# A change to a kernel

A Trainium2 kernel in raw Bass. Each change is traced through the code before it is run; then its result is given, and at the end why.

## The inputs

From the reference program:

~~~python
kernel_name = 'mk_sandwich_d1_jaxref_r8_0d0db9'
~~~

The reference program's inputs, by name, type and shape:

~~~text
L0_attn_x: float32 [4, 1024, 128]
L0_attn_segment_pos: int32 [8, 512]
L0_attn_a_param: float32 [128]
L0_attn_ig_w: float32 [8, 16, 16]
L0_attn_ig_b: float32 [8, 16]
L0_attn_ag_w: float32 [8, 16, 16]
L0_attn_ag_b: float32 [8, 16]
L0_ffn_gate_w: float32 [8, 128]
L0_ffn_expert_bias: float32 [8]
L0_ffn_w_up: float32 [8, 176, 128]
L0_ffn_w_down: float32 [8, 128, 176]
L0_ffn_shared_w_up: float32 [176, 128]
L0_ffn_shared_w_down: float32 [128, 176]
~~~

## The kernel

This version passes the check below. Parts that the changes do not touch are left out, as marked.

~~~python
from contextlib import ExitStack
import concourse.bass as bass
from concourse import mybir
ALU = mybir.AluOpType
ACT = mybir.ActivationFunctionType
AX = mybir.AxisListType
F32 = mybir.dt.float32
BF16 = mybir.dt.bfloat16
P = 128
LN_EPS = 1e-5
MULT_FLOOR = 1e-7
PREFIX_FLOOR = 1e-7
LN_PREFIX_FLOOR = -16.11809565095832
RGLRU_C = 8.0
def sandwich_kernel(nc, x, a_param, ig_w, ig_b, ag_w, ag_b, gate_w, expert_bias,
                    w_up, w_down, shared_up, shared_down, out):
    B, T, D = x.shape
    H, BW, _ = ig_w.shape
    E, HID, _ = w_up.shape
    TOK = B * T
    NT = TOK // P
    GT = 4
    GW = GT * P
    NG = TOK // GW
    GPB = NG // B
    HT = E * HID // P
    SH = HID // 2
    NUP = HT + 2
    assert D == P and E * HID % P == 0 and NG == B * GPB and T == GPB * GW
    DOWN = []
# ... lines 31 to 33 left out
            if lo < hi:
                DOWN.append((j, e, lo, hi))
    NBLK = len(DOWN)
    CHUNKS = [(0, 4), (4, 8), (8, HT), (HT, NUP)]
    POOL_SQ = (1, 3, 5, 9, HT, HT + 1)
    NPOOL = len(POOL_SQ)
    NPOOL_E = sum(k < HT for k in POOL_SQ)
    x_dram = x.rearrange("b (c p) d -> p (b c) d", p=P)
    out_dram = out.rearrange("b (c p) d -> p (b c) d", p=P)
    with ExitStack() as ctx:
        def sb(name, shape, dt=F32):
            return ctx.enter_context(nc.sbuf_tensor(name, shape, dt))
        def ps(name, shape, dt=F32):
            return ctx.enter_context(nc.psum_tensor(name, shape, dt))
        def sem(name):
            return ctx.enter_context(nc.semaphore(name))
        psT = ps("psT", [P, GT, P])
        psF = ps("psF", [P, 512])
# ... lines 52 to 55 left out
        wgx = sb("wgx", [P, P])
        wga = sb("wga", [P, P])
        gate_nat = sb("gate_nat", [E, P])
        gateT = sb("gateT", [P, E])
        ebias = sb("ebias", [P, E])
        rank = sb("rank", [P, E])
        gw_nat = sb("gw_nat", [P, 2, BW])
        head = sb("head", [P, H])
        cols = sb("cols", [P, 16])
# ... lines 65 to 72 left out
        x_tok = sb("x_tok", [P, NT, P])
# ... lines 74 to 81 left out
        x3T = sb("x3T", [P, 2, GW])
        x3b = sb("x3b", [P, 2, GW], BF16)
        gb = sb("gb", [P, 2, HT, GW], BF16)
        hs = sb("hs", [SH, 2, 2, GW])
        zs = sb("zs", [P, 2, E, P], BF16)
        fs = sb("fs", [P, 2, GT, P])
        ob = sb("ob", [P, 2, GT, P])
        st = sb("st", [P, NT, 6])
# ... lines 90 to 92 left out
        nmr = sb("nmr", [P, 4, NT])
        kk = sb("kk", [P, NT])
        er = sb("er", [P, GT, E])
        rt = sb("rt", [P, 12, GT, E])
        rm = sb("rm", [P, 4, GT])
        w2 = sb("w2", [P, NT, E])
        laf = la[:, :, :].rearrange("p b (g n) -> p (b g) n", n=GW)
        zeroc, epsc, igb, agb, apar, sp4, sp8 = (cols[:, i:i + 1] for i in range(7))
        spt = cols[:, 7:12]
        s_x = [sem(f"s_xload{g}") for g in range(NG)]
        s_wg0 = sem("s_wg0")
        s_gates = sem("s_gates")
# ... lines 105 to 113 left out
        s_sp = sem("s_sp")
        s_spd = sem("s_spd")
# ... lines 116 to 118 left out
        s_dv = sem("s_dv")
        s_rv = sem("s_rv")
# ... lines 121 to 123 left out
        s_nm = [sem(f"s_nm{k}") for k in range(4)]
        s_xn = sem("s_xn")
        s_xn3 = sem("s_xn3")
# ... lines 127 to 143 left out
        s_x3p = sem("s_x3p")
        s_x3 = sem("s_x3")
        s_x3b = sem("s_x3b")
        s_rt = sem("s_rlog")
        s_er = sem("s_er")
        s_w = sem("s_w")
        s_up = sem("s_up")
        s_relu = sem("s_relu")
        s_sqd = sem("s_sqd")
        s_sqp = sem("s_sqp")
        s_down = sem("s_down")
        s_zs = sem("s_zs")
        s_f = sem("s_f")
        s_fe = sem("s_fe")
        s_y = sem("s_y")
        s_kk = sem("s_kk")
        s_wgb = sem("s_wgb")
        s_o2 = sem("s_o2")
        s_out = [sem(f"s_out{k}") for k in range(2)]
        block = ctx.enter_context(nc.Block())
        def tiles(g):
            return slice(g * GT, (g + 1) * GT)
        PREP = [("up", 0, 4), ("up", 4, 8), ("up", 8, HT), ("down", 0, 4), ("down", 4, 8),
                ("down", 8, HT), ("small", 0, 5)]
        @block.sync
        def _(sp):
            for g in range(NG):
                sp.dma_start(x_tok[:, tiles(g), :], x_dram[:, tiles(g), :]).then_inc(s_x[g], 16)
            for g in range(NG):
                sp.wait_ge(s_o2, g + 1)
                sp.dma_start(out_dram[:, tiles(g), :], ob[:, g % 2, :, :]).then_inc(s_out[g % 2], 16)
            for k in range(2):
                sp.wait_ge(s_out[k], 16 * NG // 2)
        @block.gpsimd
        def _(pool):
# ... lines 179 to 191 left out
            def normalise(k, g, done):
                pool.wait_ge(s_nm[k], g + 1)
                for i in range(GT):
                    t = g * GT + i
                    last = nc.gpsimd.tensor_scalar(xn_tok[:, g % 2, i, :], x_tok[:, t, :], rstd[:, k, t:t + 1],
                                                   nmr[:, k, t:t + 1], ALU.mult, ALU.add)
                last.then_inc(done, 1)
# ... lines 199 to 207 left out
                if hi < P:
                    nc.gpsimd.affine_select(out=wdT[:, n, :], in_=wdT[:, n, :], compare_op=ALU.is_ge, fill=0.0,
                                            base=hi - 1, pattern=[[0, P]], channel_multiplier=-1).then_inc(s_wm, 1)
            for g in range(NG):
                pool.wait_ge(s_u, g + 1)
                pool.wait_ge(s_m, g + 1)
                nc.gpsimd.tensor_tensor(gx[:, g, :], gx[:, g, :], mu[:, g, :], ALU.mult).then_inc(s_n, 1)
            def squares(g, i):
                for k in range(*CHUNKS[i]):
                    if k not in POOL_SQ:
                        continue
                    pool.wait_ge(s_relu, NUP * g + k + 1)
                    v = gb[:, g % 2, k, :] if k < HT else hs[:, g % 2, k - HT, :]
                    nc.gpsimd.tensor_tensor(v, v, v, ALU.mult).then_inc(s_sqp, 1)
            for g in range(-2, NG + 1):
                for i in range(GT):
                    if i == 2 and g + 2 < NG:
                        if g + 2 >= 2:
                            pool.wait_ge(s_x3p, g + 1)
                        normalise(2, g + 2, s_xn3)
                    if -1 <= g < NG - 1:
                        squares(g + 1, i)
                    if i == 3 and g >= 1:
                        d = g - 1
                        pool.wait_ge(s_y, d + 1)
                        if d >= 2:
                            pool.wait_ge(s_out[d % 2], 16 * (d // 2))
                        nc.gpsimd.tensor_tensor(ob[:, d % 2, :, :], fs[:, d % 2, :, :], x_tok[:, tiles(d), :],
                                                ALU.add).then_inc(s_o2, 1)
        @block.scalar
        def _(act):
# ... lines 239 to 254 left out
            def inv_std(k, g):
                act.wait_ge(s_st[k], g + 1)
                nc.scalar.activation(lnv[:, k, tiles(g)], mv[:, k, tiles(g), 1], ACT.Ln, bias=epsc).then_inc(s_ln, 1)
                lncount[0] += 1
                act.wait_ge(s_ln, lncount[0])
                nc.scalar.activation(rstd[:, k, tiles(g)], lnv[:, k, tiles(g)], ACT.Exp,
                                     scale=-0.5).then_inc(s_r[k], 1)
            def copy_xT(g):
                act.wait_ge(s_xp, g + 1)
                nc.scalar.copy(xT[:, g, :], psU[:, g % 2, :]).then_inc(s_xT, 1)
            act.wait_ge(s_const, 1)
            act.wait_ge(s_gates, 16 * 5)
            nc.scalar.activation(spt[:, 0:1], apar, ACT.Abs).then_inc(s_sp, 1)
            act.wait_ge(s_sp, 1)
            nc.scalar.activation(spt[:, 1:2], spt[:, 0:1], ACT.Exp, scale=-1.0).then_inc(s_sp, 1)
            act.wait_ge(s_spd, 1)
            nc.scalar.activation(spt[:, 3:4], spt[:, 2:3], ACT.Ln).then_inc(s_sp, 1)
            for g in range(NG):
                inv_std(0, g)
            act.wait_ge(s_spd, 6)
            nc.scalar.preload_act_table_set("exp_and_others")
            copy_xT(0)
            for g in range(NG):
                if g + 1 < NG:
                    copy_xT(g + 1)
                act.wait_ge(s_z, g + 1)
                zx = psZ[:, g % 2, 0:4, :].rearrange("p e d -> p (e d)")
                za = psZ[:, g % 2, 4:8, :].rearrange("p e d -> p (e d)")
                nc.scalar.activation(laf[:, g, :], za, ACT.Tanh, bias=agb, scale=0.5).then_inc(s_ta, 1)
                nc.scalar.activation(gx[:, g, :], zx, ACT.Tanh, bias=igb, scale=0.5).then_inc(s_t, 1)
                act.wait_ge(s_ta, g + 1)
                nc.scalar.activation(mu[:, g, :], laf[:, g, :], ACT.Exp, bias=sp8, scale=sp8).then_inc(s_a2, 1)
            for g in range(NG):
                act.wait_ge(s_ym, g + 1)
                nc.scalar.activation(mu[:, g, :], mu[:, g, :], ACT.Sqrt, scale=-0.25).then_inc(s_m, 1)
            nc.scalar.preload_act_table_set("natural_log_exp_and_others")
            def ratio(b):
                act.wait_ge(s_lq, b + 1)
                nc.scalar.activation(qs[:, b, 1:T], qs[:, b, 1:T], ACT.Exp).then_inc(s_q, 1)
            def relu(g, k):
                n = NUP * g + k
                act.wait_ge(s_up, n + 1)
                if g >= 2 and k == 0:
                    act.wait_ge(s_down, GT * (g - 1))
                if g >= 2 and k == HT:
                    act.wait_ge(s_f, GT * (g - 1))
                if k < HT:
                    nc.scalar.activation(gb[:, g % 2, k, :], psU[:, n % 2, :], ACT.Relu).then_inc(s_relu, 1)
                else:
                    nc.scalar.activation(hs[:, g % 2, k - HT, :], psU[0:SH, n % 2, :], ACT.Relu).then_inc(s_relu, 1)
            ratio(0)
            for g in range(-2, NG + 1):
                for i in range(GT):
                    t = GT * g + i
                    c, d = g + 2, g - 1
                    ups = list(range(*CHUNKS[i])) if -1 <= g < NG - 1 else []
                    if i == 1 and c < NG:
                        inv_std(1, c)
                    if i == 2 and c < NG:
                        inv_std(2, c)
                    if i == 3 and c < NG:
                        act.wait_ge(s_x3p, c + 1)
                        if c >= 2:
                            act.wait_ge(s_up, NUP * (c - 1))
                        flat = psT[:, :, :].rearrange("p t d -> p (t d)")
                        nc.scalar.copy(x3T[:, c % 2, :], flat).then_inc(s_x3, 1)
                        nc.scalar.copy(x3b[:, c % 2, :], flat).then_inc(s_x3b, 1)
                    for k in ups[:2]:
                        relu(g + 1, k)
                    if i == 1 and d >= 0:
                        inv_std(3, d)
                    for k in ups[2:]:
                        relu(g + 1, k)
                    if i == 2 and d >= 0:
                        act.wait_ge(s_kk, d + 1)
                        for ii in range(GT):
                            u = d * GT + ii
                            v = fs[:, d % 2, ii, :]
                            last = nc.scalar.activation(v, v, ACT.Identity, bias=kk[:, u:u + 1],
                                                        scale=rstd[:, 3, u:u + 1])
                        last.then_inc(s_y, 1)
                    if 1 <= t <= NT:
                        u = t - 1
                        act.wait_ge(s_f, u + 1)
                        if u >= 2 * GT and u % GT == 0:
                            act.wait_ge(s_o2, u // GT - 1)
                        nc.scalar.copy(fs[:, (u // GT) % 2, u % GT, :], psF[:, 0:P]).then_inc(s_fe, 1)
                    if i == 3 and c < NG:
                        act.wait_ge(s_rt, c + 1)
                        if c >= 1:
                            act.wait_ge(s_w, c)
                        nc.scalar.activation(er[:, :, :], psT[:, :, 0:E], ACT.Exp, scale=-1.0).then_inc(s_er, 1)
                    if i == 0 and 0 <= g + 1 and g % 2 == 1 and (g + 3) // 2 < B:
                        ratio((g + 3) // 2)
        @block.tensor
        def _(pe):
            def prepare(n):
                kind, lo, hi = PREP[n]
                if n >= 2:
                    pe.wait_ge(s_we, n - 1)
                dst = psT if n % 2 == 0 else psF[:, :].rearrange("p (t d) -> p t d", d=P)
                if kind == "up":
                    pe.wait_ge(s_wup, 16)
                    for j in range(lo, hi):
                        last = nc.tensor.transpose(dst[:, j - lo, :], wup_nat[:, j, :], ident[:, :])
                elif kind == "down":
                    pe.wait_ge(s_wdn, 16)
                    for j in range(lo, hi):
                        last = nc.tensor.transpose(dst[:, j - lo, :], wdn_nat[:, j * P:(j + 1) * P], ident[:, :])
                else:
                    pe.wait_ge(s_wsh, 32)
                    pe.wait_ge(s_wrt, 32)
                    for c in range(2):
                        nc.tensor.transpose(dst[:, c, 0:SH], sup_nat[:, c, :], ident[0:SH, 0:SH])
                        nc.tensor.transpose(dst[0:SH, 2 + c, :], sdn_nat[:, c * SH:(c + 1) * SH], ident[:, :])
                    last = nc.tensor.transpose(dst[:, 0, SH:SH + E], gate_nat[:, :], ident[0:E, 0:E])
                last.then_inc(s_wt, 1)
# ... lines 372 to 379 left out
            def transpose_x(g):
                pe.wait_ge(s_xn, g + 1)
                if g >= 2:
                    pe.wait_ge(s_xT, g - 1)
                for i in range(GT):
                    last = nc.tensor.transpose(psU[:, g % 2, i * P:(i + 1) * P], xn_tok[:, g % 2, i, :], ident[:, :])
                last.then_inc(s_xp, 1)
            pe.wait_ge(s_id, 1)
            transpose_x(0)
            pe.wait_ge(s_wgb, 2)
            for g in range(NG):
                if g + 1 < NG:
                    transpose_x(g + 1)
                if g < len(PREP):
                    prepare(g)
                gates(g)
            def up(g, k):
                n = NUP * g + k
                if k == 0:
                    pe.wait_ge(s_x3b, g + 1)
                if n >= 2:
                    pe.wait_ge(s_relu, n - 1)
                else:
                    pe.wait_ge(s_xT, NG)
                if k < HT:
                    nc.tensor.matmul(psU[:, n % 2, :], wupT[:, k, :], x3b[:, g % 2, :],
                                     start=True, stop=True).then_inc(s_up, 1)
                else:
                    nc.tensor.matmul(psU[0:SH, n % 2, :], supT[:, k - HT, :], x3T[:, g % 2, :],
                                     start=True, stop=True).then_inc(s_up, 1)
# ... lines 410 to 433 left out
            def total(t):
                g, i = divmod(t, GT)
                if i == 0:
                    pe.wait_ge(s_sqp, NPOOL * (g + 1))
                pe.wait_ge(s_zs, t + 1)
                if t >= 1:
                    pe.wait_ge(s_fe, t)
                for e in range(E):
                    nc.tensor.matmul(psF[:, 0:P], identb[:, :], zs[:, t % 2, e, :], start=e == 0, stop=False)
                for c in range(2):
                    last = nc.tensor.matmul(psF[:, 0:P], hs[:, g % 2, c, i * P:(i + 1) * P], sdnT[:, c, :],
                                            start=False, stop=c == 1)
                last.then_inc(s_f, 1)
            n_masked = sum((lo > 0) + (hi < P) for _, _, lo, hi in DOWN)
            pe.wait_ge(s_idb, 1)
            pe.wait_ge(s_we, len(PREP))
            for g in range(-2, NG + 1):
                for i in range(GT):
                    t = GT * g + i
                    c = g + 2
                    ups = list(range(*CHUNKS[i])) if -1 <= g < NG - 1 else []
                    if i == 0 and c < NG:
                        pe.wait_ge(s_h, c + 1)
                        if c >= 1:
                            pe.wait_ge(s_er, c)
                        for ii in range(GT):
                            last = nc.tensor.transpose(psT[:, ii, :], hT[:, c % 2, ii * P:(ii + 1) * P], ident[:, :])
                        last.then_inc(s_hp, 1)
                    for k in ups[:2]:
                        up(g + 1, k)
                    if 0 <= t < NT:
                        down(t)
                    for k in ups[2:]:
                        up(g + 1, k)
                    if 1 <= t <= NT:
                        total(t - 1)
                    if i == 2 and c < NG:
                        pe.wait_ge(s_xn3, c + 1)
                        pe.wait_ge(s_x2, c + 1)
                        for ii in range(GT):
                            last = nc.tensor.transpose(psT[:, ii, :], xn_tok[:, c % 2, ii, :], ident[:, :])
                        last.then_inc(s_x3p, 1)
                    if i == 3 and c < NG:
                        pe.wait_ge(s_x3b, c + 1)
                        for ii in range(GT):
                            last = nc.tensor.matmul(psT[:, ii, 0:E], x3T[:, c % 2, ii * P:(ii + 1) * P],
                                                    gateT[:, :], start=True, stop=True)
                        last.then_inc(s_rt, 1)
        @block.vector
        def _(dve):
            stc = [0]
            def bn(k, g, src):
                for i in range(GT):
                    last = nc.vector.bn_stats(st[:, g * GT + i, :], src(i))
                last.then_inc(s_dv, 1)
                stc[0] += 1
            def aggregate(k, g):
                dve.wait_ge(s_dv, stc[0])
                for i in range(GT):
                    last = nc.vector.bn_aggr(mv[:, k, g * GT + i, :], st[:, g * GT + i, :])
                last.then_inc(s_st[k], 1)
            def statistics(k, g, src):
                bn(k, g, src)
                aggregate(k, g)
            def neg_mean(k, g):
                dve.wait_ge(s_r[k], g + 1)
                return nc.vector.scalar_tensor_tensor(out=nmr[:, k, tiles(g)], in0=mv[:, k, tiles(g), 0], scalar=-1.0,
                                                      in1=rstd[:, k, tiles(g)], op0=ALU.mult, op1=ALU.mult
                                                      ).then_inc(s_nm[k], 1)
            nc.vector.memset(zeroc, 0.0)
            nc.vector.memset(epsc, LN_EPS).then_inc(s_const, 1)
            nc.vector.memset(qs[:, :, 0:1], 0.0)
            nc.vector.memset(Ls[:, :, 0:1], -LN_PREFIX_FLOOR)
            dve.wait_ge(s_id, 1)
            nc.vector.tensor_copy(identb[:, :], ident[:, :]).then_inc(s_idb, 1)
            dve.wait_ge(s_gates, 16 * 5)
            dve.wait_ge(s_wg0, 3)
            for n, w in enumerate((wgx, wga)):
                nc.vector.tensor_tensor(w[:, :].rearrange("p (h j) -> p h j", h=H),
                                        gw_nat[:, n, :].unsqueeze(1).broadcast_to([P, H, BW]),
                                        head[:, :].unsqueeze(2).broadcast_to([P, H, BW]), ALU.mult).then_inc(s_wgb, 1)
            dve.wait_ge(s_sp, 2)
            nc.vector.tensor_scalar(spt[:, 2:3], spt[:, 1:2], 1.0, None, ALU.add).then_inc(s_spd, 1)
            dve.wait_ge(s_sp, 3)
            nc.vector.scalar_tensor_tensor(out=spt[:, 4:5], in0=apar, scalar=0.0, in1=spt[:, 3:4],
                                           op0=ALU.max, op1=ALU.add).then_inc(s_spd, 1)
            dve.wait_ge(s_spd, 2)
            nc.vector.tensor_scalar(sp4, spt[:, 4:5], -RGLRU_C / 2, None, ALU.mult).then_inc(s_spd, 1)
            nc.vector.tensor_scalar(sp8, spt[:, 4:5], -RGLRU_C, None, ALU.mult).then_inc(s_spd, 1)
            nc.vector.tensor_scalar(igb, igb, 0.5, None, ALU.mult).then_inc(s_spd, 1)
            nc.vector.tensor_scalar(agb, agb, 0.5, None, ALU.mult).then_inc(s_spd, 1)
            for g in range(NG):
                dve.wait_ge(s_x[g], 16)
                statistics(0, g, lambda i: x_tok[:, g * GT + i, :])
                if g >= 1:
                    neg_mean(0, g - 1)
            neg_mean(0, NG - 1)
            def evacuate(n):
                kind, lo, hi = PREP[n]
                dve.wait_ge(s_wt, n + 1)
                src = psT if n % 2 == 0 else psF[:, :].rearrange("p (t d) -> p t d", d=P)
                if kind == "up":
                    nc.vector.tensor_copy(wupT[:, lo:hi, :], src[:, 0:hi - lo, :]).then_inc(s_we, 1)
                elif kind == "down":
                    for m, (j, e, _, _) in enumerate(DOWN):
# ... lines 539 to 545 left out
            def prefix(b):
                dve.wait_ge(s_la, GPB * (b + 1))
                nc.vector.tensor_tensor_scan(Ls[:, b, 1:T], la[:, b, 0:T - 1], zeroc.broadcast_to([P, T - 1]),
                                             -LN_PREFIX_FLOOR, ALU.add, ALU.max).then_inc(s_L, 1)
                dve.wait_ge(s_L, b + 1)
                nc.vector.scalar_tensor_tensor(out=qs[:, b, 1:T], in0=Ls[:, b, 0:T - 1], scalar=-1.0,
                                               in1=la[:, b, 0:T - 1], op0=ALU.mult, op1=ALU.max).then_inc(s_lq, 1)
            dve.wait_ge(s_spd, 6)
            for g in range(NG):
                dve.wait_ge(s_t, g + 1)
                nc.vector.scalar_tensor_tensor(out=gx[:, g, :], in0=gx[:, g, :], scalar=1.0, in1=xT[:, g, :],
                                               op0=ALU.add, op1=ALU.mult).then_inc(s_u, 1)
                if g < len(PREP):
                    evacuate(g)
# ... lines 560 to 565 left out
            def scan(c):
                b, half = divmod(c, GPB)
                dve.wait_ge(s_q, b + 1)
                dve.wait_ge(s_n, c + 1)
                if half:
                    dve.wait_ge(s_h, c)
                if c >= 2:
                    dve.wait_ge(s_hp, c - 1)
                nc.vector.tensor_tensor_scan(hT[:, c % 2, :], qs[:, b, half * GW:(half + 1) * GW], gx[:, c, :],
                                             hT[:, (c - 1) % 2, GW - 1:GW] if half else 0.0,
                                             ALU.mult, ALU.add).then_inc(s_h, 1)
            def squares(g, i):
                for k in range(*CHUNKS[i]):
                    if k in POOL_SQ:
                        continue
                    dve.wait_ge(s_relu, NUP * g + k + 1)
                    v = gb[:, g % 2, k, :]
                    nc.vector.tensor_tensor(v, v, v, ALU.mult).then_inc(s_sqd, 1)
            rtc = [0]
            def link(ins):
                rtc[0] += 1
                ins.then_inc(s_rv, 1)
                dve.wait_ge(s_rv, rtc[0])
            def router(g):
                def R(n):
                    return rt[:, n, :, :]
                def over_e(v):
                    return v.unsqueeze(2).broadcast_to([P, GT, E])
                def over_t(v):
                    return v.unsqueeze(1).broadcast_to([P, GT, E])
                tt = nc.vector.tensor_tensor
                dve.wait_ge(s_er, g + 1)
                link(nc.vector.tensor_scalar(R(0), er[:, :, :], 1.0, None, ALU.add))
                link(nc.vector.reciprocal(R(1), R(0)))
                link(tt(R(2), R(1), over_t(ebias[:, :]), ALU.add))
                chosen = []
                for pick in range(2):
                    src, key, hot = 2 + 4 * pick, 3 + 4 * pick, 5 + 4 * pick
                    link(nc.vector.tensor_reduce(rm[:, 2 * pick, :], R(src), AX.X, ALU.max))
                    link(tt(R(key), R(src), over_e(rm[:, 2 * pick, :]), ALU.is_equal))
                    link(tt(R(key + 1), R(key), over_t(rank[:, :]), ALU.mult))
                    link(nc.vector.tensor_reduce(rm[:, 2 * pick + 1, :], R(key + 1), AX.X, ALU.max))
                    link(tt(R(hot), R(key + 1), over_e(rm[:, 2 * pick + 1, :]), ALU.is_equal))
                    chosen.append(R(hot))
                    if pick == 0:
                        link(nc.vector.scalar_tensor_tensor(out=R(6), in0=R(hot), scalar=-3e38, in1=R(2),
                                                            op0=ALU.mult, op1=ALU.add))
                link(tt(R(10), chosen[0], chosen[1], ALU.add))
                link(tt(R(11), R(10), R(1), ALU.mult))
                tt(w2[:, tiles(g), :], R(11), R(11), ALU.mult).then_inc(s_w, 1)
            dve.wait_ge(s_rank, E)
            dve.wait_ge(s_wrt, 32)
            prefix(1)
            scan(0)
            for g in range(-2, NG + 1):
                for i in range(GT):
                    t = GT * g + i
                    c, d = g + 2, g - 1
                    if i == 0 and 0 <= g + 1 < NG:
                        router(g + 1)
                    if 0 <= t < NT:
                        dve.wait_ge(s_down, t + 1)
                        if t >= 2:
                            dve.wait_ge(s_f, t - 1)
                        nc.vector.tensor_tensor(zs[:, t % 2, :, :], psZ[:, t % 2, :, :],
                                                w2[:, t, :].unsqueeze(2).broadcast_to([P, E, P]),
                                                ALU.mult).then_inc(s_zs, 1)
                    if i == 0 and c < NG:
                        dve.wait_ge(s_hp, c + 1)
                        statistics(1, c, lambda ii: psT[:, ii, :])
                    if i == 1 and d >= 0:
                        dve.wait_ge(s_fe, GT * (d + 1))
                        statistics(3, d, lambda ii: fs[:, d % 2, ii, :])
                    if i == 1 and c < NG:
                        neg_mean(1, c)
                        for ii in range(GT):
                            u = c * GT + ii
                            last = nc.vector.scalar_tensor_tensor(out=x_tok[:, u, :], in0=psT[:, ii, :],
                                                                  scalar=rstd[:, 1, u:u + 1], in1=x_tok[:, u, :],
                                                                  op0=ALU.mult, op1=ALU.add)
                        last.then_inc(s_x2, 1)
                        dve.wait_ge(s_x2, c + 1)
                        statistics(2, c, lambda ii: x_tok[:, c * GT + ii, :])
                    if i == 2 and c < NG:
                        neg_mean(2, c)
                    if i == 2 and d >= 0:
                        neg_mean(3, d)
                        dve.wait_ge(s_nm[3], d + 1)
                        nc.vector.tensor_tensor(kk[:, tiles(d)], nmr[:, 1, tiles(d)], nmr[:, 3, tiles(d)],
                                                ALU.add).then_inc(s_kk, 1)
                    if i == 3 and c + 1 < NG:
                        scan(c + 1)
                    if -1 <= g < NG - 1:
                        squares(g + 1, i)
                    if i == 0 and g in (-1, 0):
                        prefix(g + 3)
_INS = ['L0_attn_x', 'L0_attn_a_param', 'L0_attn_ig_w', 'L0_attn_ig_b', 'L0_attn_ag_w', 'L0_attn_ag_b',
        'L0_ffn_gate_w', 'L0_ffn_expert_bias', 'L0_ffn_w_up', 'L0_ffn_w_down', 'L0_ffn_shared_w_up',
        'L0_ffn_shared_w_down']
def kernel(**inputs):
# ... lines 666 to 671 left out
    for name in _INS:
        a = _np.ascontiguousarray(inputs[name])
        arrays[f"in_{name}_dram"] = a
        args.append(nc.dram_tensor(f"in_{name}_dram", a.shape, _mybir.dt.from_np(a.dtype), kind="ExternalInput").ap())
    shape = inputs['L0_attn_x'].shape
    args.append(nc.dram_tensor("out_0_dram", shape, _mybir.dt.float32, kind="ExternalOutput").ap())
# ... lines 678 to 681 left out
~~~

## The check

Each version is built for the chip and then run in the instruction-level simulator with its race detector on. The run must end, and the outputs must be finite and agree with the reference within bounds. A version can fail by a data race, a semaphore race, a deadlock, NaN or inf, wrong values, a read of memory that it has not written, or a refusal by the build. The simulator fills memory that was never written with NaN and refuses most reads of bytes that still belong to an earlier tile. The race detector takes semaphore waits and drains, with what follows from them, as order. Queue order serves between TensorE's matmuls and transposes, except in the row-tile case below; on another engine it does not order a compute instruction's write after an earlier compute instruction's read, whatever the distance. It also counts as data races, when nothing orders them, two engines on one PSUM bank and 32-partition quadrant, reads included; two matmuls from different row tiles of one tiling mode into one bank and quadrant; and two Pool instructions in which different Q7 cores both read or both write the same 16 partitions, the cores being counted from each operand's start partition. A wait on an engine's compute instruction covers its earlier compute instructions. Most reads of SBUF or PSUM bytes last written under another tensor's name are refused, padding included.

## Change 1, to the kernel above

~~~diff
--- before.py
+++ after.py
@@ -34,10 +34,14 @@
             if lo < hi:
                 DOWN.append((j, e, lo, hi))
     NBLK = len(DOWN)
-    CHUNKS = [(0, 4), (4, 8), (8, HT), (HT, NUP)]
+    CHUNKS = [(HT, NUP), (0, 4), (4, 8), (8, HT)]
     POOL_SQ = (1, 3, 5, 9, HT, HT + 1)
     NPOOL = len(POOL_SQ)
     NPOOL_E = sum(k < HT for k in POOL_SQ)
+    NROUTER = 17
+    def ups_of(g, i):
+        e = g + (i > 0)
+        return [(e, k) for k in range(*CHUNKS[i])] if 0 <= e < NG else []
     x_dram = x.rearrange("b (c p) d -> p (b c) d", p=P)
     out_dram = out.rearrange("b (c p) d -> p (b c) d", p=P)
     with ExitStack() as ctx:
@@ -97,8 +101,8 @@
         rm = sb("rm", [P, 4, GT])
         w2 = sb("w2", [P, NT, E])
         laf = la[:, :, :].rearrange("p b (g n) -> p (b g) n", n=GW)
-        zeroc, epsc, igb, agb, apar, sp4, sp8 = (cols[:, i:i + 1] for i in range(7))
-        spt = cols[:, 7:12]
+        zeroc, epsc, onec, igb, agb, apar, sp4, sp8 = (cols[:, i:i + 1] for i in range(8))
+        spt = cols[:, 8:13]
         s_x = [sem(f"s_xload{g}") for g in range(NG)]
         s_wg0 = sem("s_wg0")
         s_gates = sem("s_gates")
@@ -208,27 +212,27 @@
                 if hi < P:
                     nc.gpsimd.affine_select(out=wdT[:, n, :], in_=wdT[:, n, :], compare_op=ALU.is_ge, fill=0.0,
                                             base=hi - 1, pattern=[[0, P]], channel_multiplier=-1).then_inc(s_wm, 1)
-            for g in range(NG):
+            def gate_input(g):
                 pool.wait_ge(s_u, g + 1)
                 pool.wait_ge(s_m, g + 1)
                 nc.gpsimd.tensor_tensor(gx[:, g, :], gx[:, g, :], mu[:, g, :], ALU.mult).then_inc(s_n, 1)
-            def squares(g, i):
-                for k in range(*CHUNKS[i]):
-                    if k not in POOL_SQ:
-                        continue
-                    pool.wait_ge(s_relu, NUP * g + k + 1)
-                    v = gb[:, g % 2, k, :] if k < HT else hs[:, g % 2, k - HT, :]
-                    nc.gpsimd.tensor_tensor(v, v, v, ALU.mult).then_inc(s_sqp, 1)
+            for g in range(GPB):
+                gate_input(g)
             for g in range(-2, NG + 1):
                 for i in range(GT):
-                    if i == 2 and g + 2 < NG:
-                        if g + 2 >= 2:
-                            pool.wait_ge(s_x3p, g + 1)
-                        normalise(2, g + 2, s_xn3)
-                    if -1 <= g < NG - 1:
-                        squares(g + 1, i)
-                    if i == 3 and g >= 1:
-                        d = g - 1
+                    c, d = g + 2, g - 1
+                    if i == 0 and GPB <= g + 2 + GPB - 0 < NG:
+                        gate_input(g + 2 + GPB)
+                    if i == 3 and c < NG:
+                        if c >= 2:
+                            pool.wait_ge(s_x3p, c - 1)
+                        normalise(2, c, s_xn3)
+                    for e, k in ups_of(g, i):
+                        if k in POOL_SQ:
+                            pool.wait_ge(s_relu, NUP * e + k + 1)
+                            v = gb[:, e % 2, k, :] if k < HT else hs[:, e % 2, k - HT, :]
+                            nc.gpsimd.tensor_tensor(v, v, v, ALU.mult).then_inc(s_sqp, 1)
+                    if i == 3 and d >= 0:
                         pool.wait_ge(s_y, d + 1)
                         if d >= 2:
                             pool.wait_ge(s_out[d % 2], 16 * (d // 2))
@@ -263,20 +267,22 @@
                 act.wait_ge(s_xp, g + 1)
                 nc.scalar.copy(xT[:, g, :], psU[:, g % 2, :]).then_inc(s_xT, 1)
             act.wait_ge(s_const, 1)
+            inv_std(0, 0)
+            inv_std(0, 1)
             act.wait_ge(s_gates, 16 * 5)
             nc.scalar.activation(spt[:, 0:1], apar, ACT.Abs).then_inc(s_sp, 1)
             act.wait_ge(s_sp, 1)
             nc.scalar.activation(spt[:, 1:2], spt[:, 0:1], ACT.Exp, scale=-1.0).then_inc(s_sp, 1)
-            act.wait_ge(s_spd, 1)
-            nc.scalar.activation(spt[:, 3:4], spt[:, 2:3], ACT.Ln).then_inc(s_sp, 1)
+            act.wait_ge(s_sp, 2)
+            nc.scalar.activation(spt[:, 3:4], spt[:, 1:2], ACT.Ln, bias=onec).then_inc(s_sp, 1)
+            for g in range(2, NG):
+                inv_std(0, g)
+                copy_xT(g - 2)
+            act.wait_ge(s_spd, 5)
+            nc.scalar.preload_act_table_set("exp_and_others")
             for g in range(NG):
-                inv_std(0, g)
-            act.wait_ge(s_spd, 6)
-            nc.scalar.preload_act_table_set("exp_and_others")
-            copy_xT(0)
-            for g in range(NG):
-                if g + 1 < NG:
-                    copy_xT(g + 1)
+                if g < 2:
+                    copy_xT(NG - 2 + g)
                 act.wait_ge(s_z, g + 1)
                 zx = psZ[:, g % 2, 0:4, :].rearrange("p e d -> p (e d)")
                 za = psZ[:, g % 2, 4:8, :].rearrange("p e d -> p (e d)")
@@ -307,24 +313,34 @@
                 for i in range(GT):
                     t = GT * g + i
                     c, d = g + 2, g - 1
-                    ups = list(range(*CHUNKS[i])) if -1 <= g < NG - 1 else []
+                    if i == 0 and 0 <= c - 1 < NG:
+                        act.wait_ge(s_x3p, c)
+                        if c - 1 >= 2:
+                            act.wait_ge(s_up, NUP * (c - 2))
+                        flat = psT[:, :, :].rearrange("p t d -> p (t d)")
+                        nc.scalar.copy(x3T[:, (c - 1) % 2, :], flat).then_inc(s_x3, 1)
+                        nc.scalar.copy(x3b[:, (c - 1) % 2, :], flat).then_inc(s_x3b, 1)
+                    if i == 3 and c < NG:
+                        inv_std(2, c)
+                    for e, k in ups_of(g, i):
+                        relu(e, k)
+                    if 1 <= t <= NT:
+                        u = t - 1
+                        act.wait_ge(s_f, u + 1)
+                        if u >= 2 * GT and u % GT == 0:
+                            act.wait_ge(s_o2, u // GT - 1)
+                        nc.scalar.copy(fs[:, (u // GT) % 2, u % GT, :], psF[:, 0:P]).then_inc(s_fe, 1)
+                    if i == 0 and 0 <= c - 1 < NG:
+                        act.wait_ge(s_rt, c)
+                        if c - 1 >= 1:
+                            act.wait_ge(s_w, c - 1)
+                        nc.scalar.activation(er[:, :, :], psT[:, :, 0:E], ACT.Exp, scale=-1.0).then_inc(s_er, 1)
+                    if i == 0 and c % 2 == 1 and (c + 1) // 2 < B:
+                        ratio((c + 1) // 2)
                     if i == 1 and c < NG:
                         inv_std(1, c)
-                    if i == 2 and c < NG:
-                        inv_std(2, c)
-                    if i == 3 and c < NG:
-                        act.wait_ge(s_x3p, c + 1)
-                        if c >= 2:
-                            act.wait_ge(s_up, NUP * (c - 1))
-                        flat = psT[:, :, :].rearrange("p t d -> p (t d)")
-                        nc.scalar.copy(x3T[:, c % 2, :], flat).then_inc(s_x3, 1)
-                        nc.scalar.copy(x3b[:, c % 2, :], flat).then_inc(s_x3b, 1)
-                    for k in ups[:2]:
-                        relu(g + 1, k)
                     if i == 1 and d >= 0:
                         inv_std(3, d)
-                    for k in ups[2:]:
-                        relu(g + 1, k)
                     if i == 2 and d >= 0:
                         act.wait_ge(s_kk, d + 1)
                         for ii in range(GT):
@@ -333,19 +349,6 @@
                             last = nc.scalar.activation(v, v, ACT.Identity, bias=kk[:, u:u + 1],
                                                         scale=rstd[:, 3, u:u + 1])
                         last.then_inc(s_y, 1)
-                    if 1 <= t <= NT:
-                        u = t - 1
-                        act.wait_ge(s_f, u + 1)
-                        if u >= 2 * GT and u % GT == 0:
-                            act.wait_ge(s_o2, u // GT - 1)
-                        nc.scalar.copy(fs[:, (u // GT) % 2, u % GT, :], psF[:, 0:P]).then_inc(s_fe, 1)
-                    if i == 3 and c < NG:
-                        act.wait_ge(s_rt, c + 1)
-                        if c >= 1:
-                            act.wait_ge(s_w, c)
-                        nc.scalar.activation(er[:, :, :], psT[:, :, 0:E], ACT.Exp, scale=-1.0).then_inc(s_er, 1)
-                    if i == 0 and 0 <= g + 1 and g % 2 == 1 and (g + 3) // 2 < B:
-                        ratio((g + 3) // 2)
         @block.tensor
         def _(pe):
             def prepare(n):
@@ -451,7 +454,21 @@
                 for i in range(GT):
                     t = GT * g + i
                     c = g + 2
-                    ups = list(range(*CHUNKS[i])) if -1 <= g < NG - 1 else []
+                    ups = ups_of(g, i)
+                    for e, k in ups[:2]:
+                        up(e, k)
+                    if 0 <= t < NT:
+                        down(t)
+                    for e, k in ups[2:]:
+                        up(e, k)
+                    if 1 <= t <= NT:
+                        total(t - 1)
+                    if i == 0 and 0 <= c - 1 < NG:
+                        pe.wait_ge(s_x3b, c)
+                        for ii in range(GT):
+                            last = nc.tensor.matmul(psT[:, ii, 0:E], x3T[:, (c - 1) % 2, ii * P:(ii + 1) * P],
+                                                    gateT[:, :], start=True, stop=True)
+                        last.then_inc(s_rt, 1)
                     if i == 0 and c < NG:
                         pe.wait_ge(s_h, c + 1)
                         if c >= 1:
@@ -459,26 +476,12 @@
                         for ii in range(GT):
                             last = nc.tensor.transpose(psT[:, ii, :], hT[:, c % 2, ii * P:(ii + 1) * P], ident[:, :])
                         last.then_inc(s_hp, 1)
-                    for k in ups[:2]:
-                        up(g + 1, k)
-                    if 0 <= t < NT:
-                        down(t)
-                    for k in ups[2:]:
-                        up(g + 1, k)
-                    if 1 <= t <= NT:
-                        total(t - 1)
-                    if i == 2 and c < NG:
+                    if i == 3 and c < NG:
                         pe.wait_ge(s_xn3, c + 1)
                         pe.wait_ge(s_x2, c + 1)
                         for ii in range(GT):
                             last = nc.tensor.transpose(psT[:, ii, :], xn_tok[:, c % 2, ii, :], ident[:, :])
                         last.then_inc(s_x3p, 1)
-                    if i == 3 and c < NG:
-                        pe.wait_ge(s_x3b, c + 1)
-                        for ii in range(GT):
-                            last = nc.tensor.matmul(psT[:, ii, 0:E], x3T[:, c % 2, ii * P:(ii + 1) * P],
-                                                    gateT[:, :], start=True, stop=True)
-                        last.then_inc(s_rt, 1)
         @block.vector
         def _(dve):
             stc = [0]
@@ -501,32 +504,35 @@
                                                       in1=rstd[:, k, tiles(g)], op0=ALU.mult, op1=ALU.mult
                                                       ).then_inc(s_nm[k], 1)
             nc.vector.memset(zeroc, 0.0)
+            nc.vector.memset(onec, 1.0)
             nc.vector.memset(epsc, LN_EPS).then_inc(s_const, 1)
             nc.vector.memset(qs[:, :, 0:1], 0.0)
             nc.vector.memset(Ls[:, :, 0:1], -LN_PREFIX_FLOOR)
             dve.wait_ge(s_id, 1)
             nc.vector.tensor_copy(identb[:, :], ident[:, :]).then_inc(s_idb, 1)
-            dve.wait_ge(s_gates, 16 * 5)
-            dve.wait_ge(s_wg0, 3)
-            for n, w in enumerate((wgx, wga)):
-                nc.vector.tensor_tensor(w[:, :].rearrange("p (h j) -> p h j", h=H),
-                                        gw_nat[:, n, :].unsqueeze(1).broadcast_to([P, H, BW]),
-                                        head[:, :].unsqueeze(2).broadcast_to([P, H, BW]), ALU.mult).then_inc(s_wgb, 1)
-            dve.wait_ge(s_sp, 2)
-            nc.vector.tensor_scalar(spt[:, 2:3], spt[:, 1:2], 1.0, None, ALU.add).then_inc(s_spd, 1)
-            dve.wait_ge(s_sp, 3)
-            nc.vector.scalar_tensor_tensor(out=spt[:, 4:5], in0=apar, scalar=0.0, in1=spt[:, 3:4],
-                                           op0=ALU.max, op1=ALU.add).then_inc(s_spd, 1)
-            dve.wait_ge(s_spd, 2)
-            nc.vector.tensor_scalar(sp4, spt[:, 4:5], -RGLRU_C / 2, None, ALU.mult).then_inc(s_spd, 1)
-            nc.vector.tensor_scalar(sp8, spt[:, 4:5], -RGLRU_C, None, ALU.mult).then_inc(s_spd, 1)
-            nc.vector.tensor_scalar(igb, igb, 0.5, None, ALU.mult).then_inc(s_spd, 1)
-            nc.vector.tensor_scalar(agb, agb, 0.5, None, ALU.mult).then_inc(s_spd, 1)
+            def gate_constants():
+                dve.wait_ge(s_gates, 16 * 5)
+                dve.wait_ge(s_wg0, 3)
+                for n, w in enumerate((wgx, wga)):
+                    nc.vector.tensor_tensor(w[:, :].rearrange("p (h j) -> p h j", h=H),
+                                            gw_nat[:, n, :].unsqueeze(1).broadcast_to([P, H, BW]),
+                                            head[:, :].unsqueeze(2).broadcast_to([P, H, BW]), ALU.mult
+                                            ).then_inc(s_wgb, 1)
+                nc.vector.tensor_scalar(igb, igb, 0.5, None, ALU.mult).then_inc(s_spd, 1)
+                nc.vector.tensor_scalar(agb, agb, 0.5, None, ALU.mult).then_inc(s_spd, 1)
+                dve.wait_ge(s_sp, 3)
+                nc.vector.scalar_tensor_tensor(out=spt[:, 4:5], in0=apar, scalar=0.0, in1=spt[:, 3:4],
+                                               op0=ALU.max, op1=ALU.add).then_inc(s_spd, 1)
+                dve.wait_ge(s_spd, 3)
+                nc.vector.tensor_scalar(sp4, spt[:, 4:5], -RGLRU_C / 2, None, ALU.mult).then_inc(s_spd, 1)
+                nc.vector.tensor_scalar(sp8, spt[:, 4:5], -RGLRU_C, None, ALU.mult).then_inc(s_spd, 1)
             for g in range(NG):
                 dve.wait_ge(s_x[g], 16)
                 statistics(0, g, lambda i: x_tok[:, g * GT + i, :])
                 if g >= 1:
                     neg_mean(0, g - 1)
+                if g == 3:
+                    gate_constants()
             neg_mean(0, NG - 1)
             def evacuate(n):
                 kind, lo, hi = PREP[n]
@@ -550,7 +556,7 @@
                 dve.wait_ge(s_L, b + 1)
                 nc.vector.scalar_tensor_tensor(out=qs[:, b, 1:T], in0=Ls[:, b, 0:T - 1], scalar=-1.0,
                                                in1=la[:, b, 0:T - 1], op0=ALU.mult, op1=ALU.max).then_inc(s_lq, 1)
-            dve.wait_ge(s_spd, 6)
+            dve.wait_ge(s_spd, 5)
             for g in range(NG):
                 dve.wait_ge(s_t, g + 1)
                 nc.vector.scalar_tensor_tensor(out=gx[:, g, :], in0=gx[:, g, :], scalar=1.0, in1=xT[:, g, :],
@@ -574,19 +580,11 @@
                 nc.vector.tensor_tensor_scan(hT[:, c % 2, :], qs[:, b, half * GW:(half + 1) * GW], gx[:, c, :],
                                              hT[:, (c - 1) % 2, GW - 1:GW] if half else 0.0,
                                              ALU.mult, ALU.add).then_inc(s_h, 1)
-            def squares(g, i):
-                for k in range(*CHUNKS[i]):
-                    if k in POOL_SQ:
-                        continue
-                    dve.wait_ge(s_relu, NUP * g + k + 1)
-                    v = gb[:, g % 2, k, :]
-                    nc.vector.tensor_tensor(v, v, v, ALU.mult).then_inc(s_sqd, 1)
-            rtc = [0]
-            def link(ins):
-                rtc[0] += 1
-                ins.then_inc(s_rv, 1)
-                dve.wait_ge(s_rv, rtc[0])
-            def router(g):
+            def square(e, k):
+                dve.wait_ge(s_relu, NUP * e + k + 1)
+                v = gb[:, e % 2, k, :]
+                nc.vector.tensor_tensor(v, v, v, ALU.mult).then_inc(s_sqd, 1)
+            def router(g, n):
                 def R(n):
                     return rt[:, n, :, :]
                 def over_e(v):
@@ -594,49 +592,87 @@
                 def over_t(v):
                     return v.unsqueeze(1).broadcast_to([P, GT, E])
                 tt = nc.vector.tensor_tensor
-                dve.wait_ge(s_er, g + 1)
-                link(nc.vector.tensor_scalar(R(0), er[:, :, :], 1.0, None, ALU.add))
-                link(nc.vector.reciprocal(R(1), R(0)))
-                link(tt(R(2), R(1), over_t(ebias[:, :]), ALU.add))
-                chosen = []
-                for pick in range(2):
-                    src, key, hot = 2 + 4 * pick, 3 + 4 * pick, 5 + 4 * pick
-                    link(nc.vector.tensor_reduce(rm[:, 2 * pick, :], R(src), AX.X, ALU.max))
-                    link(tt(R(key), R(src), over_e(rm[:, 2 * pick, :]), ALU.is_equal))
-                    link(tt(R(key + 1), R(key), over_t(rank[:, :]), ALU.mult))
-                    link(nc.vector.tensor_reduce(rm[:, 2 * pick + 1, :], R(key + 1), AX.X, ALU.max))
-                    link(tt(R(hot), R(key + 1), over_e(rm[:, 2 * pick + 1, :]), ALU.is_equal))
-                    chosen.append(R(hot))
-                    if pick == 0:
-                        link(nc.vector.scalar_tensor_tensor(out=R(6), in0=R(hot), scalar=-3e38, in1=R(2),
-                                                            op0=ALU.mult, op1=ALU.add))
-                link(tt(R(10), chosen[0], chosen[1], ALU.add))
-                link(tt(R(11), R(10), R(1), ALU.mult))
-                tt(w2[:, tiles(g), :], R(11), R(11), ALU.mult).then_inc(s_w, 1)
+                if n == 0:
+                    dve.wait_ge(s_er, g + 1)
+                    ins = nc.vector.tensor_scalar(R(0), er[:, :, :], 1.0, None, ALU.add)
+                else:
+                    dve.wait_ge(s_rv, (NROUTER - 1) * g + n)
+                if n == 1:
+                    ins = nc.vector.reciprocal(R(1), R(0))
+                if n == 2:
+                    ins = tt(R(2), R(1), over_t(ebias[:, :]), ALU.add)
+                pick, m = divmod(n - 3, 6)
+                src, key, hot = 2 + 4 * pick, 3 + 4 * pick, 5 + 4 * pick
+                if 3 <= n <= 13:
+                    if m == 0:
+                        ins = nc.vector.tensor_reduce(rm[:, 2 * pick, :], R(src), AX.X, ALU.max)
+                    if m == 1:
+                        ins = tt(R(key), R(src), over_e(rm[:, 2 * pick, :]), ALU.is_equal)
+                    if m == 2:
+                        ins = tt(R(key + 1), R(key), over_t(rank[:, :]), ALU.mult)
+                    if m == 3:
+                        ins = nc.vector.tensor_reduce(rm[:, 2 * pick + 1, :], R(key + 1), AX.X, ALU.max)
+                    if m == 4:
+                        ins = tt(R(hot), R(key + 1), over_e(rm[:, 2 * pick + 1, :]), ALU.is_equal)
+                    if m == 5:
+                        ins = nc.vector.scalar_tensor_tensor(out=R(6), in0=R(5), scalar=-3e38, in1=R(2),
+                                                             op0=ALU.mult, op1=ALU.add)
+                if n == 14:
+                    ins = tt(R(10), R(5), R(9), ALU.add)
+                if n == 15:
+                    ins = tt(R(11), R(10), R(1), ALU.mult)
+                if n == 16:
+                    ins = tt(w2[:, tiles(g), :], R(11), R(11), ALU.mult)
+                    ins.then_inc(s_w, 1)
+                else:
+                    ins.then_inc(s_rv, 1)
             dve.wait_ge(s_rank, E)
             dve.wait_ge(s_wrt, 32)
             prefix(1)
-            scan(0)
             for g in range(-2, NG + 1):
                 for i in range(GT):
                     t = GT * g + i
                     c, d = g + 2, g - 1
-                    if i == 0 and 0 <= g + 1 < NG:
-                        router(g + 1)
                     if 0 <= t < NT:
                         dve.wait_ge(s_down, t + 1)
+                        if i == 0:
+                            dve.wait_ge(s_w, g + 1)
                         if t >= 2:
                             dve.wait_ge(s_f, t - 1)
                         nc.vector.tensor_tensor(zs[:, t % 2, :, :], psZ[:, t % 2, :, :],
                                                 w2[:, t, :].unsqueeze(2).broadcast_to([P, E, P]),
                                                 ALU.mult).then_inc(s_zs, 1)
+                    steps = iter(range(6 * (i - 1), min(6 * i, NROUTER)) if i and 0 <= g + 1 < NG else ())
+                    def route():
+                        for n in steps:
+                            router(g + 1, n)
+                            break
                     if i == 0 and c < NG:
+                        scan(c)
+                    if i == 0 and g in (-2, -1):
+                        prefix(g + 4)
+                    if i == 1 and c < NG:
                         dve.wait_ge(s_hp, c + 1)
-                        statistics(1, c, lambda ii: psT[:, ii, :])
-                    if i == 1 and d >= 0:
-                        dve.wait_ge(s_fe, GT * (d + 1))
-                        statistics(3, d, lambda ii: fs[:, d % 2, ii, :])
-                    if i == 1 and c < NG:
+                        bn(1, c, lambda ii: psT[:, ii, :])
+                        route()
+                        aggregate(1, c)
+                    route()
+                    if 2 <= t <= NT + 1:
+                        u = t - 2
+                        dve.wait_ge(s_fe, u + 1)
+                        ins = nc.vector.bn_stats(st[:, u, :], fs[:, (u // GT) % 2, u % GT, :])
+                        if u % GT == GT - 1:
+                            ins.then_inc(s_dv, 1)
+                            stc[0] += 1
+                            route()
+                            aggregate(3, d)
+                    if i == 2 and d >= 0:
+                        neg_mean(3, d)
+                        route()
+                        dve.wait_ge(s_nm[3], d + 1)
+                        nc.vector.tensor_tensor(kk[:, tiles(d)], nmr[:, 1, tiles(d)], nmr[:, 3, tiles(d)],
+                                                ALU.add).then_inc(s_kk, 1)
+                    if i == 2 and c < NG:
                         neg_mean(1, c)
                         for ii in range(GT):
                             u = c * GT + ii
@@ -644,21 +680,20 @@
                                                                   scalar=rstd[:, 1, u:u + 1], in1=x_tok[:, u, :],
                                                                   op0=ALU.mult, op1=ALU.add)
                         last.then_inc(s_x2, 1)
+                        route()
                         dve.wait_ge(s_x2, c + 1)
-                        statistics(2, c, lambda ii: x_tok[:, c * GT + ii, :])
-                    if i == 2 and c < NG:
+                        bn(2, c, lambda ii: x_tok[:, c * GT + ii, :])
+                        route()
+                        aggregate(2, c)
+                    if i == 3 and c < NG:
                         neg_mean(2, c)
-                    if i == 2 and d >= 0:
-                        neg_mean(3, d)
-                        dve.wait_ge(s_nm[3], d + 1)
-                        nc.vector.tensor_tensor(kk[:, tiles(d)], nmr[:, 1, tiles(d)], nmr[:, 3, tiles(d)],
-                                                ALU.add).then_inc(s_kk, 1)
-                    if i == 3 and c + 1 < NG:
-                        scan(c + 1)
-                    if -1 <= g < NG - 1:
-                        squares(g + 1, i)
-                    if i == 0 and g in (-1, 0):
-                        prefix(g + 3)
+                    route()
+                    for e, k in ups_of(g, i):
+                        if k not in POOL_SQ:
+                            square(e, k)
+                            route()
+                    for n in steps:
+                        router(g + 1, n)
 _INS = ['L0_attn_x', 'L0_attn_a_param', 'L0_attn_ig_w', 'L0_attn_ig_b', 'L0_attn_ag_w', 'L0_attn_ag_b',
         'L0_ffn_gate_w', 'L0_ffn_expert_bias', 'L0_ffn_w_up', 'L0_ffn_w_down', 'L0_ffn_shared_w_up',
         'L0_ffn_shared_w_down']
~~~

### Trace

**Step 1. The hunks, in order.**
- `CHUNKS` is rotated so that `(HT, NUP)` comes first. `NROUTER = 17` and `ups_of(g, i)` are added, with e = g at i = 0 and e = g+1 otherwise.
- `cols`: `onec` takes column 2, the later names shift by one, and `spt = cols[:, 8:13]`.
- Pool: `gate_input` runs for GPB groups first and the rest inside the main loop. `normalise(2, c)` moves to i = 3. Squares follow `ups_of`.
- ACT prologue: `inv_std(0, 0)` and `inv_std(0, 1)` go first. The softplus uses `bias=onec`. A loop over g = 2..NG-1 does `inv_std(0, g)` then `copy_xT(g - 2)`, and the last two copies sit in the gate loop.
- ACT main loop: the x3T/x3b copies and `er` move to i = 0 of the next g, `inv_std(2)` moves to i = 3, and `ratio` moves.
- PE main loop: ups go first, the router matmul is at i = 0, then the h transposes. The x3 transposes are at i = 3. The router matmul and both sets of transposes use psT.
- DVE prologue: `onec` memset, `gate_constants()` at g == 3, `s_spd` total 5.
- DVE main loop: router split into 17 steps on `s_rv`, `scan(c)` at i = 0, prefix one trip earlier, per-tile bn_stats of fs, and statistics spread out.

**Step 2. Sizes.** `prefix(g + 4)` for g = -2, -1 indexes b = 2 and 3. PE prepares `if g < len(PREP)` with 7 entries and later waits `s_we` for 7, so NG ≥ 7. `ratio` treats groups in pairs, so GPB = 2, B = 4 and NG = 8 fit every printed count. `cols` has 16 columns and `spt` ends at 13, so it fits.

**Step 3. onec and softplus.** Is `onec` written before ACT reads it? The DVE order is zeroc, onec, then epsc with `.then_inc(s_const, 1)`. A wait on an engine's compute instruction covers its earlier compute instructions, and ACT has `act.wait_ge(s_const, 1)`. Inside the softplus the waits are now only on `s_gates` and on its own `s_sp` 1 and 2; its wait on DVE's `s_spd` is gone. On DVE, `s_spd` reaches 1 and 2 at igb and agb and 3 at `spt[:, 4:5]`, then `dve.wait_ge(s_spd, 3)`, and sp4 and sp8 bring it to 5. Closed.

**Step 4. DVE prologue against ACT.** At DVE g = 1 and 2, `neg_mean(0, 0)` and `neg_mean(0, 1)` need `s_r[0]` 1 and 2, which come from ACT's first two `inv_std`. At g = 3, `neg_mean(0, 2)` needs `inv_std(0, 2)`, which ACT issues after the softplus and before `copy_xT(0)`. `gate_constants` then needs `s_sp` 3, already given, and raises `s_wgb` to 2. No loop up to here.

**Step 5. ACT's moved copies against PE.** Does PE reach the transposes that `copy_xT(g - 2)` needs while ACT has not yet run a tanh? The ACT order for NG = 8 is:
- g=2: inv_std(0,2), copy_xT(0), needs `s_xp` 1.
- g=3: inv_std(0,3), copy_xT(1), needs 2.
- g=4: copy_xT(2), needs 3.
- g=5: copy_xT(3), needs 4.
- g=6: inv_std(0,6), copy_xT(4), needs 5.
- g=7: inv_std(0,7), copy_xT(5), needs 6.
- Only then the `s_spd` wait, the table preload and the tanh loop.

The PE order is transpose_x(0), the wait for `s_wgb` 2, then:
- g=0: transpose_x(1), prepare(0), gates(0).
- g=1: transpose_x(2), which waits `s_xT` 1 (given by copy_xT(0)), prepare(1), gates(1).
- g=2: transpose_x(3), which waits `s_xT` 2, then prepare(2).
- g=3: transpose_x(4), which gives `s_xp` 5.

prepare(2) holds `if n >= 2: pe.wait_ge(s_we, n - 1)`, so it waits for `s_we` 1. The body of gates is left out. It is not needed, since prepare's wait is printed.

**Step 6. Who raises s_we to 1?** `evacuate(0)` does, with `nc.vector.tensor_copy(wupT[:, lo:hi, :], ...).then_inc(s_we, 1)`. It is called in the DVE loop after `dve.wait_ge(s_t, g + 1)`, that is `s_t` ≥ 1. `s_t` is raised by ACT's `nc.scalar.activation(gx[:, g, :], zx, ACT.Tanh, ...)`, which stands after the whole g = 2..7 loop.
- ACT stands at copy_xT(4): `act.wait_ge(s_xp, 5)`.
- PE stands in prepare(2): `s_we` ≥ 1, before transpose_x(4).
- DVE cannot reach evacuate(0). It stands even earlier: after `neg_mean(0, 6)` it needs `neg_mean(0, NG - 1)`, so `s_r[0]` ≥ 8, and that comes from inv_std(0,7), behind copy_xT(4) on ACT.

Each queue issues in order, so nothing passes its wait. The cycle is ACT → PE → DVE → ACT and does not depend on timing.

**Step 7. Could something else break it?** In the earlier ACT order, all `inv_std` ran first with no copies between them, then copy_xT(0), copy_xT(1) and tanh(0). That gave `s_t` 1 with only `s_xp` 2, so DVE evacuated entry 0 before PE needed it. That interleaving is what the change removes. Another raiser of `s_we` before then would have to evacuate psT. Pool cannot: the Trainium skill's PSUM page says GpSimd has no PSUM access. A few ACT lines before `inv_std` are left out, but they precede the PE transposes and show no name connected with `s_we`.

**Step 8. The main loop, briefly.**
- psT cycle: h transposes wait `s_er` c, x3 transposes wait `s_x2` c+1, the router matmul waits `s_x3b` c, and `er` waits `s_rt` c. This is closed in order.
- Router: step 0 waits `s_er` g+1, each later step n waits `16*g + n`, and each group adds 16 to `s_rv`. Step 16 raises `s_w`, and zs at i = 0 waits `s_w` g+1 before the next group rewrites R(11). Closed.
- Ups: group e runs k = 0..HT-1 at g = e-1 and the shared pair at g = e, i = 0, so n stays consecutive. The x3T reuse wait `NUP * (c - 2)` covers group c-3.
- `scan(c)` rewrites `hT[c % 2]`, which scan(c-1) read when c is even. The intervening wait `s_hp` ≥ c, with PE's `s_h` ≥ c, orders it.
- xn_tok reuse keeps `s_x3p` ≥ c-1. The fs statistics wait `s_fe` u+1 and end at u = NT-1, i = 1 of g = NG.

**Step 9. Weighing.** No race, unwritten read or illegal operand was found in what runs before the stall. The cycle in steps 5 and 6 lies in the prologue and holds on every schedule. The forecast is that the run stops with ACT waiting on `s_xp` 5, PE on `s_we` 1 and DVE on `s_r[0]` 8.

Verdict before the run: it deadlocks (chance of passing: 3 in 100).

### Result

The version deadlocked.

~~~text
DeadlockException: Deadlock detected!
simulate(): machine quiescent with 18 timeline(s) still parked — deadlock:
  core 0 I-1005: parked on SemWait { wait: SyncWait { sync_type: semaphore, id: 122, ant_name: Some("s_we"), wait_mode: sem_ge_imm, wait_value: Some(1), wait_reg: None }, receive_overhead_ns: 12 }
  core 0 I-133: parked on SemWait { wait: SyncWait { sync_type: semaphore, id: 141, ant_name: Some("s_xp"), wait_mode: sem_ge_imm, wait_value: Some(5), wait_reg: None }, receive_overhead_ns: 8 }
  core 0 I-2374: parked on SemWait { wait: SyncWait { sync_type: semaphore, id: 131, ant_name: Some("s_r0"), wait_mode: sem_ge_imm, wait_value: Some(8), wait_reg: None }, receive_overhead_ns: 7 }
  core 0 I-405: parked on SemWait { wait: SyncWait { sync_type: semaphore, id: 141, ant_name: Some("s_xp"), wait_mode: sem_ge_imm, wait_value: Some(5), wait_reg: None }, receive_overhead_ns: 8 }
[cut]
~~~

## Trying a fix

Steps 5 and 6 found this cycle: `s_xp` 5 on ACT, `s_we` 1 on PE, `s_r0` 8 on DVE. Copies 0 to 3 passed, so only later copies must follow tanh. The fourth wait is another `s_xp` 5, and one of the two is likely Pool's; the message is cut after it.

~~~diff
--- before.py
+++ after.py
@@ -278,10 +278,11 @@
             for g in range(2, NG):
                 inv_std(0, g)
-                copy_xT(g - 2)
+                if g < 6:
+                    copy_xT(g - 2)
             act.wait_ge(s_spd, 5)
             nc.scalar.preload_act_table_set("exp_and_others")
             for g in range(NG):
-                if g < 2:
-                    copy_xT(NG - 2 + g)
+                if 2 <= g < NG - 2:
+                    copy_xT(g + 2)
                 act.wait_ge(s_z, g + 1)
                 zx = psZ[:, g % 2, 0:4, :].rearrange("p e d -> p (e d)")
~~~

ACT now reaches `inv_std(0, 7)` and tanh(0), so `evacuate(0)` releases `prepare(2)`. Each later `copy_xT(g + 2)` needs transposes behind `prepare(g)` and `gates(g)`, which tanh(g) needs anyway; `prepare(g)` needs only tanh(g-2). Copies 0 to 7 still run once, in order. The new risk is the main loop, now reached for the first time: its psT chain, router counts and shared squares close on paper, but the left-out `down` body rests on likely counts. Chance of passing: 85 in 100.

The patched version passed the check.

The run confirms that the cycle is gone and that the main loop passes; neither of its two edits was run alone, and no chip ran the patched version. It cures the fault but gives up copies 4 and 5 among the statistics. "must follow tanh" holds for the printed PE order; issuing `transpose_x(4)` before `prepare(2)` would free copy 4 from it. "needs only tanh(g-2)" omits waits such as `pe.wait_ge(s_wup, 16)`. Pool's wait and the `down` counts were guesses at left-out lines.

## Why change 1 failed

A wait on an in-order queue can be met only by work that does not stand behind that same wait. In the first kernel the `prepare` wait was harmless: all `inv_std` came first, and only two copies stood before tanh(0) on ACT.

These are real semaphore waits, so a chip would hang as well; the Trainium skill's hang page lists an unsatisfiable set of waits as a kernel-level cause.

The trace in hindsight. The forecast of the trace was right, and steps 5 and 6 decided it. Step 7 leaned on left-out ACT lines when it said they "precede the PE transposes"; the message settles the doubt, since `s_we` never reached 1. Its "before PE needed it" is too strong for the first kernel: PE may have waited in `prepare(2)` there, but nothing that tanh(0) needed stood behind that wait. The value on `s_r0` fits NG = 8, which step 2 had inferred from printed counts; it rules out 7, but a larger NG would park DVE on 8 as well. The failing run did not reach the main loop of step 8; the patched version ran through it and passed.

To carry over. When work that waits is moved ahead of other work on one engine's queue, list each engine's waits in issue order and check that no wait depends, through any chain of engines, on work queued behind it.
